# A change to a kernel

A Trainium2 kernel in raw Bass. Each change is traced through the code before it is run; then its result is given, and at the end why.

## The inputs

From the reference program:

~~~python
kernel_name = 'mk_adj_resnorm_d4_adj_r2_6e0825'
~~~

The reference program's inputs, by name, type and shape:

~~~text
x: float32 [8, 1024, 64]
adj: float32 [1024, 1024]
L0_gnn_H: float32 [1024, 64]
L0_gnn_W: float32 [64, 64]
L0_gnn_W_ind: float32 [64, 64]
L0_gnn_a_node: float32 [64]
L0_gnn_a_gn: float32 [64]
L0_gnn_a_ge: float32 [64]
L0_gnn_fcW: float32 [64, 128]
L0_gnn_fcb: float32 [128]
L0_gnn_av: float32 [128]
L1_gnn_Wh: float32 [8, 64, 128]
L1_gnn_bh: float32 [8, 128]
L1_gnn_W_out: float32 [1024, 64]
L1_gnn_b_out: float32 [64]
L2_gnn_intervention_value: float32 [1, 64]
L2_gnn_W1: float32 [64, 128]
L2_gnn_b1: float32 [64]
L2_gnn_W2: float32 [64, 64]
L2_gnn_b2: float32 [64]
L3_gnn_W: float32 [64, 64]
L3_gnn_a: float32 [128]
~~~

## The kernel

This version passes the check below. Parts that the changes do not touch are left out, as marked.

~~~python
from contextlib import ExitStack
import numpy as np
import concourse.bass as bass
from concourse import mybir
F32 = mybir.dt.float32
F16 = mybir.dt.float16
BF16 = mybir.dt.bfloat16
I32 = mybir.dt.int32
ACT = mybir.ActivationFunctionType
ALU = mybir.AluOpType
AX = mybir.AxisListType
P = 128
B, N, D = 8, 1024, 64
NT = N // P
HEADS, HID = 8, 128
E = 64
HALF = 512
NEG = -1.0e30
LOWEST = -3.0e38
SPLIT = 4096.0
# ... lines 21 to 23 left out
FREE = 1
class Mem:
    def __init__(self, nc, ctx, tag=""):
        self.nc, self.ctx, self.tag, self.sems = nc, ctx, tag, []
    def sb(self, name, shape, dt=F32):
        return self.ctx.enter_context(self.nc.sbuf_tensor(self.tag + name, shape, dt))
    def ps(self, name, shape, dt=F32):
        return self.ctx.enter_context(self.nc.psum_tensor(self.tag + name, shape, dt))
    def sem(self, name):
        if not self.sems:
            self.ctx.callback(self.clear)
        self.sems.append(self.nc.alloc_semaphore(self.tag + name))
        return self.sems[-1]
# ... lines 37 to 39 left out
def cols(i, width=P):
    return slice(i * width, (i + 1) * width)
def apart(eng, c):
    eng.sem_inc(c["passed"], 1)
def make_constants(nc, c):
    with ExitStack() as ctx:
        m = Mem(nc, ctx)
        zeroed = m.sem("ident_zeroed")
# ... lines 48 to 50 left out
            def _(pool):
                pool.memset(c["ident"][:, :], 0.0).then_inc(zeroed, 1)
                pool.wait_ge(zeroed, 1)
                pool.affine_select(out=c["ident"][:, :], in_=c["ident"][:, :], compare_op=ALU.not_equal, fill=1.0,
                                   base=0, pattern=[[-1, P]], channel_multiplier=1).then_inc(built, 1)
                pool.wait_ge(built, 1)
                pool.tensor_copy(c["ident16"][:, :], c["ident"][:, :]).then_inc(built, 1)
                pool.wait_ge(built, 2)
# ... lines 59 to 63 left out
            def _(sp):
                for dst, src in pairs:
                    sp.dma_start(dst, src).then_inc(loaded, 16)
                sp.wait_ge(loaded, 16 * len(pairs))
def layer_norm(nc, X, tag, pairs=(), out=None):
    CH = 4
    with ExitStack() as ctx:
# ... lines 71 to 77 left out
        S = {k: m.sem("ln_" + k + tag) for k in ("sum", "mean", "centred", "centred_pool", "squared", "square_sum",
                                                 "var", "std", "rstd", "done", "done_pool", "stored")}
# ... lines 80 to 86 left out
        DVE, POOL = slice(0, GD), slice(GD, G)
        with nc.Block() as block:
# ... lines 89 to 103 left out
            def _(dve):
# ... lines 105 to 123 left out
                def scale(k):
# ... lines 125 to 138 left out
            def _(pool):
# ... lines 140 to 143 left out
                def scale(k):
# ... lines 145 to 154 left out
            def _(act):
                for k in range(CH + 1):
                    if k < CH:
                        act.wait_ge(S["centred"], k + 1)
                        act.wait_ge(S["centred_pool"], k + 1)
                        act.activation(sq[:, k, :, :], rows(k, slice(0, G)), ACT.Square).then_inc(S["squared"], 1)
                    if k:
                        act.wait_ge(S["var"], k)
                        act.activation(std[:, k - 1, :], var[:, k - 1, :], ACT.Sqrt).then_inc(S["std"], 1)
def l0_prepare(nc, w, X, st):
    LANES = 2
    with ExitStack() as ctx:
        m = Mem(nc, ctx)
        W2 = m.sb("W2", [D, 2 * D])
        WT2 = m.sb("WT2", [D, 2 * D])
        wvec = m.sb("wvec", [D, 3])
        ones = m.sb("ones0", [P, P])
# ... lines 172 to 193 left out
        def each_lane(eng, steps, ahead=()):
            def pair(b, last=False):
# ... lines 196 to 209 left out
        S = {k: m.sem("l0_" + k) for k in (
            "projected", "projected_n", "projected_c", "projected_g", "ht_copied", "slope", "lrelu", "h_copied", "masked", "nmax", "alpha_exp", "alpha_inv", "alpha", "alphaT_ps",
            "alphaT", "agg_ps", "agg", "agg_exp", "agg_relu", "he", "edge_ps", "q", "Tse", "beta_t", "beta32",
            "beta_hi", "beta", "se_ps", "c_lg", "c_max", "c_sub", "c_exp", "c_sum", "c_inv", "c_ready",
            "cT_ps", "batch")}
        c_stored = [m.sem(f"l0_c_stored{l}") for l in range(LANES)]
        with nc.Block() as block:
# ... lines 217 to 239 left out
            def _(dve):
# ... lines 241 to 275 left out
                def agg(b, l):
# ... lines 277 to 279 left out
                    pairs = psN_[l][:, HALF:HALF + E].rearrange("p (j i) -> p j i", i=2)
# ... lines 281 to 300 left out
                def coef_logits(b, l):
# ... lines 302 to 309 left out
                    dve.tensor_tensor(out=alT_[l][:, :, :], in0=alT_[l][:, :, :],
                                      in1=cst_[l][:, 0, :].unsqueeze(2).broadcast_to([P, NT, E]),
                                      op=ALU.subtract).then_inc(S["c_sub"], 1)
                def coef_scale(b, l):
# ... lines 314 to 317 left out
                    dve.reciprocal(cst_[l][:, 1, :], cst_[l][:, 0, :]).then_inc(S["c_inv"], 1)
# ... lines 319 to 324 left out
            def _(act):
                act.sem_inc(S["beta_t"], LANES)
                act.sem_inc(S["batch"], LANES)
                for l in range(LANES):
                    act.sem_inc(c_stored[l], 16)
                def slope(b, l):
                    act.wait_ge(S["projected_n"], b + 1)
                    act.activation(lg_[l][:, :], psN_[l][:, :], ACT.Copy, scale=0.2).then_inc(S["slope"], 1)
# ... lines 333 to 351 left out
                def edge_tanh(b, l):
                    act.wait_ge(S["edge_ps"], b + 1)
                    act.activation(small_[l][:, 4:5], psN_[l][:, 0:1], ACT.Copy, scale=0.5).then_inc(S["q"], 1)
# ... lines 355 to 364 left out
                def copy_coefs(b, l):
                    act.wait_ge(S["cT_ps"], b + 1)
                    act.wait_ge(c_stored[l], 8 * (b - l) + 16)
                    act.activation(cT_[l][:, :], psN_[l][0:E, :], ACT.Copy).then_inc(S["batch"], 1)
# ... lines 369 to 371 left out
            def _(pe):
                pe.sem_inc(S["projected_g"], LANES)
                ident = st["ident"]
# ... lines 375 to 404 left out
                def alpha(b, l):
                    pe.wait_ge(S["alpha"], b + 1)
                    apart(pe, st)
                    for t in range(NT):
                        last = pe.transpose(psN_[l][:, cols(t, E)], al_[l][0:E, cols(t)], ident[0:E, 0:E])
# ... lines 410 to 424 left out
                def coefs(b, l):
                    pe.wait_ge(S["c_ready"], b + 1)
                    apart(pe, st)
                    for t in range(NT):
                        last = pe.transpose(psN_[l][0:E, cols(t)], alT_[l][:, t, :], ident[:, :])
                    last.then_inc(S["cT_ps"], 1)
                each_lane(pe, [project_nodes, project_gate, alpha, agg, edge, edge_score, project_ht, project_h, coefs],
                          ahead=(project_ht, project_h))
def l0_industry(nc, w, st, adjT, IND):
    PARTS = 4
    with ExitStack() as ctx:
        m = Mem(nc, ctx)
        xT = m.sb("xTi", [D, B, N])
# ... lines 438 to 443 stand in the diff
        psI = [m.ps(f"psI{i}", [P, B, D]) for i in range(2)]
        w_loaded, x_loaded = m.sem("ind_w_loaded"), [m.sem(f"ind_x_loaded{k}") for k in range(PARTS)]
        adj_loaded = [m.sem("adjrow_loaded0"), m.sem("adjrow_loaded1")]
# ... lines 447 to 452 stand in the diff
                sp.dma_start(Wi[:, :], w["Wind"]).then_inc(w_loaded, 16)
                for k in range(PARTS):
                    sp.dma_start(xT[:, cols(k, B // PARTS), :], w["xT"][:, cols(k, B // PARTS), :])\
                        .then_inc(x_loaded[k], 16)
                sp.dma_start(adjT[:, :, :], w["adjT"]).then_inc(adjT_loaded, 16)
                for t in range(NT):
# ... lines 459 to 464 stand in the diff
                    dve.wait_ge(adj_loaded[t % 2], 16 * (t // 2 + 1))
                    dve.tensor_scalar(out=st["neg"][:, t, :], in0=adj[:, t % 2, :], scalar1=0.0, scalar2=NEG,
                                      op0=ALU.is_equal, op1=ALU.mult).then_inc(deg_part, 1)
                    dve.tensor_reduce(out=deg[:, t:t + 1], in_=adj[:, t % 2, :], axis=AX.X, op=ALU.add)\
                        .then_inc(deg_part, 1)
                dve.wait_ge(deg_part, 2 * NT)
# ... lines 471 to 473 left out
                dve.reciprocal(rdeg[:, :], deg[:, :]).then_inc(deg_ready, 1)
            @block.tensor
            def _(pe):
# ... lines 477 to 485 left out
                pe.wait_ge(adjT_loaded, 16)
                pe.wait_ge(y_ready, B)
                for t in range(NT):
                    if t >= 2:
                        pe.wait_ge(ind_ready, t - 1)
                    for j in range(NT):
                        last = pe.matmul(psI[t % 2][:, :, :], adjT[:, j, cols(t)], Y[:, j, :, :],
# ... lines 493 to 495 left out
            def _(act):
                for b in range(B):
                    act.wait_ge(y_ps, b + 1)
                    act.activation(Y[:, :, b, :], psY[b % 2][:, :, :], ACT.Copy).then_inc(y_ready, 1)
                act.wait_ge(deg_ready, 1)
                for t in range(NT):
                    act.wait_ge(ind_ps, t + 1)
                    act.activation(IND[:, t, :, :], psI[t % 2][:, :, :], ACT.Copy, scale=rdeg[:, t:t + 1])\
                        .then_inc(ind_ready, 1)
def l0_edges(nc, st, gT, y):
# ... lines 506 to 508 left out
    with ExitStack() as ctx:
# ... lines 510 to 518 left out
        sel = m.sem("sel_step")
        c_loaded = [m.sem(f"edge_c_loaded{k}") for k in range(RING)]
        S = {k: m.sem("edge_" + k) for k in ("beta", "v", "relu", "exp", "elu", "y", "summed", "g")}
# ... lines 522 to 664 left out
def l0_combine(nc, w, st, X, IND, gT):
    LANES = 2
    with ExitStack() as ctx:
# ... lines 668 to 681 left out
        S = {k: m.sem("comb_" + k) for k in ("ind", "g", "tr", "indT", "fc1", "fc2", "tanh1", "tanh2", "t", "diff", "w", "w1",
                                             "gN", "d", "d2", "d3", "x")}
# ... lines 684 to 689 left out
        with nc.Block() as block:
            @block.sync
            def _(sp):
                sp.dma_start(X[:, :, :, :], w["x"]).then_inc(x_loaded, 16)
            @block.tensor
            def _(pe):
# ... lines 696 to 700 left out
                def turn(b, l):
                    pe.wait_ge(S["ind"], b + 1)
                    pe.wait_ge(S["g"], b + 1)
                    pe.wait_ge(S["tanh2"], b + 1)
                    apart(pe, st)
                    for t in range(NT):
                        pe.transpose(psF[l][0:D, cols(t)], indb[l][:, t, :], st["ident"][:, :])
                        last = pe.transpose(psGn[l][:, t, :], gb[l][:, cols(t)], st["ident"][0:D, 0:D])
                    last.then_inc(S["tr"], 1)
# ... lines 710 to 742 left out
            def _(dve):
# ... lines 744 to 748 left out
                def subtract(b, l):
# ... lines 750 to 769 left out
                def add_x(b, l):
                    dve.wait_ge(x_loaded, 16)
                    dve.wait_ge(S["d3"], b + 1)
                    dve.tensor_tensor(out=X[:, :, b, :], in0=X[:, :, b, :], in1=d[l][:, :, :], op=ALU.add)\
                        .then_inc(S["x"], 1)
                each_lane(dve, [stage_industry, copy_g, subtract, subtract_tanh, to_sigmoid, weigh, add_g, add_x])
def layer0(nc, w, c, X):
    with ExitStack() as ctx:
# ... lines 778 to 780 left out
        with ExitStack() as inner:
            mi = Mem(nc, inner)
            adjT = mi.sb("adjT0", [P, NT, N])
# ... lines 784 to 790 left out
        st["crows"] = nc.dram_tensor("coef_rows", [B * E, N], F32).ap()
# ... lines 792 to 796 left out
BIAS, SCALE_P, SCALE_N, WOUT = HID, HID + 1, HID + 2, HID + 3
WLIN = WOUT + D
SLOPE = 0.01
def l1_prepare(nc, w, c, X, st):
    with ExitStack() as ctx:
# ... lines 802 to 809 left out
        psC = m.ps("psC", [P, D])
        psX = [m.ps(f"psX{i}", [P, N], F16) for i in range(2)]
        S = {k: m.sem("l1p_" + k) for k in ("x_hi", "x_lo", "m_ps", "m_abs", "m_max", "pow2", "inv", "scale", "ms",
                                            "m_hi", "m_lo", "mask", "bb", "w_ps", "lin", "xt_ps", "xt_act", "xt_dve")}
# ... lines 814 to 863 left out
            def _(pool):
                pool.wait_ge(S["m_abs"], 2)
                pool.partition_all_reduce(top[:, 1, :], top[:, 0, :], P, bass.bass_isa.ReduceOp.max)\
                    .then_inc(S["m_max"], 1)
                pool.wait_ge(S["lin"], 1)
                pool.tensor_copy(st["H2"][:, :, :, :].rearrange("p t b f -> p (t b) f"),
                                 lin[:, :].unsqueeze(1).broadcast_to([P, NT * B, D])).then_inc(S["mask"], 1)
# ... lines 871 to 893 left out
            def _(act):
                act.wait_ge(S["m_ps"], 1)
                act.activation(Ms[:, :, :], psM[:, :, :], ACT.Abs).then_inc(S["m_abs"], 1)
                for b in range(B):
                    act.wait_ge(S["xt_ps"], b + 1)
                    act.activation(st["XT1"][D:P, b, :], psX[b % 2][0:D, :], ACT.Copy).then_inc(S["xt_act"], 1)
                    act.activation(st["XT1"][0:D, b, :], psX[b % 2][0:D, :], ACT.Copy).then_inc(S["xt_act"], 1)
def l1_heads(nc, c, st):
    U = B * HEADS
    RING = 4
    with ExitStack() as ctx:
# ... lines 905 to 930 left out
        S = {k: m.sem("l1_" + k) for k in (
            "scales", "weights", "g_ps", "g_hi", "g_lo", "gt_ps", "gt", "scores", "masked", "bias", "exps", "hi", "lo",
            "o_ps", "rinv32", "rinv_hi", "rinv", "r_ps", "r_copied", "o_scaled", "y_ps", "y", "h2_ps", "h2")}
# ... lines 934 to 947 left out
        with nc.Block() as block:
            @block.sync
            def _(sp):
                def turn(u, t, first=False):
# ... lines 952 to 967 left out
            def _(pool):
                def low(u, t, first=False):
                    g, half, r = NT * u + t, t // 4, t % 4
                    pool.wait_ge(S["hi"], g + 1)
                    if not first or half:
                        pool.wait_ge(lo_turned[r], 16 * (2 * u + half))
                    pool.tensor_tensor(out=Ln[:, r, :], in0=Z[:, r, :], in1=Hn[:, r, :], op=ALU.subtract)\
                        .then_inc(S["lo"], 1)
# ... lines 976 to 982 left out
                    pool.tensor_copy(TW[q][:, :], tab[:, u % HEADS, :]).then_inc(S["weights"], 1)
# ... lines 984 to 1097 left out
            def _(act):
# ... lines 1099 to 1103 left out
                def high(u, t, early=False):
                    g, half, r = NT * u + t, t // 4, t % 4
                    act.wait_ge(S["exps"], g + 1)
                    if not early:
                        act.wait_ge(S["lo"], g - 3)
                        act.wait_ge(hi_turned[r], 16 * (2 * u + half))
                    act.activation(Hn[:, r, :], Z[:, r, :], ACT.Copy).then_inc(S["hi"], 1)
                def g_high(u):
                    act.wait_ge(S["g_ps"], u + 1)
                    act.activation(gg[:, :, 0:D], psG[:, :].rearrange("p (t f) -> p t f", f=D), ACT.Copy,
                                   scale=1.0 / SPLIT).then_inc(S["g_hi"], 1)
                def relu(i, q, early=False):
                    act.wait_ge(S["y_ps"], i + 1)
                    if not early:
                        act.wait_ge(S["h2_ps"], i)
                    act.activation(yr[:, :], psY[:, :], ACT.Relu, bias=TW[q][:, BIAS:BIAS + 1], scale=1.0 - SLOPE)\
                        .then_inc(S["y"], 1)
# ... lines 1121 to 1144 left out
            def _(dve):
# ... lines 1146 to 1154 left out
                def bias(u, q, t):
# ... lines 1156 to 1186 left out
                def scale(i, early=False):
# ... lines 1188 to 1237 left out
def l1_output(nc, c, X, H2, bout):
    with ExitStack() as ctx:
        m = Mem(nc, ctx, "out_")
        neg, ident = c["neg"], c["ident"]
# ... lines 1242 to 1244 left out
        sc = m.sb("sc", [P, 4])
# ... lines 1246 to 1249 left out
            def _(act):
                h = H2[:, :, :, :].rearrange("p (k t) b f -> p k (t b f)", k=4)
                for k in range(4):
                    act.activation(Z[:, k, :], h[:, k, :], ACT.Abs).then_inc(absd, 1)
            @block.gpsimd
            def _(pool):
                pool.wait_ge(part_max, 5)
                pool.partition_all_reduce(top[:, 1:2], top[:, 0:1], P, bass.bass_isa.ReduceOp.max).then_inc(all_max, 1)
# ... lines 1258 to 1296 left out
        psE = [m.ps(f"psE{i}", [P, HALF]) for i in range(2)]
# ... lines 1298 to 1300 left out
        S = {k: m.sem(k) for k in (
            "h_hi", "h_lo", "xt_ps", "xt", "xg", "scores", "masked", "bias", "exps", "transposed", "hi", "lo",
            "o_ps", "ot", "on_ps", "rinv", "o1", "o2", "o3", "x")}
# ... lines 1304 to 1309 left out
        with nc.Block() as block:
            @block.gpsimd
            def _(pool):
                def add_x(i, b, half):
                    pool.wait_ge(S["o3"], i + 1)
                    dst = X[:, 4 * half:4 * half + 4, b, :]
                    pool.tensor_tensor(out=dst, in0=dst, in1=o3[:, :, :], op=ALU.add).then_inc(S["x"], 1)
# ... lines 1317 to 1325 left out
            def _(pe):
                def turn(b, q):
                    pe.wait_ge(S["h_lo"], b + 1)
                    for t in range(NT):
                        last = pe.transpose(psB16[:, cols(t)], HP[q][:, t, :], c["ident16"][:, :])
                    last.then_inc(S["xt_ps"], 1)
# ... lines 1332 to 1405 left out
            def _(act):
                def copy_turned(b, q):
                    act.wait_ge(S["xt_ps"], b + 1)
                    act.activation(XG[q][:, :], psB16, ACT.Copy).then_inc(S["xg"], 1)
                def exps(b, q, t):
                    act.wait_ge(S["bias"], NT * b + t + 1)
                    act.activation(Z[:, t % 4, :], Z[:, t % 4, :], ACT.Exp, bias=nb[:, t % 4:t % 4 + 1],
                                   scale=sc[:, 2:3], accum_out=rs[q][:, t:t + 1]).then_inc(S["exps"], 1)
                def high(b, t, first=False):
                    g = NT * b + t
                    half = t // 4
                    if t % 4 == 0 and not first:
                        act.wait_ge(S["o_ps"], 2 * b + half - 1)
                    for k in range(2):
                        act.wait_ge(S["transposed"], 2 * g + k + 1)
                        act.activation(EH[half][:, 4 * k:4 * k + 4, cols(t % 4)],
                                       psE[k][:, :].rearrange("p (j n) -> p j n", n=P), ACT.Copy).then_inc(S["hi"], 1)
                def copy_output(i, early=False):
# ... lines 1424 to 1426 left out
                    act.activation(OT[:, :], psA[:, :], ACT.Copy).then_inc(S["ot"], 1)
# ... lines 1428 to 1445 left out
            def _(dve):
                def split(b, q):
# ... lines 1448 to 1452 left out
                    dve.scalar_tensor_tensor(out=HP[q][:, :, D:2 * D], in0=h, scalar=sc[:, 0:1],
                                             in1=HP[q][:, :, 0:D], op0=ALU.mult, op1=ALU.subtract).then_inc(S["h_lo"], 1)
# ... lines 1455 to 1466 left out
                def bias(b, t):
                    dve.wait_ge(S["masked"], NT * b + t + 1)
                    dve.tensor_scalar(out=nb[:, t % 4:t % 4 + 1], in0=mx[:, t % 4:t % 4 + 1], scalar1=sc[:, 3:4],
                                      scalar2=LN_PEAK, op0=ALU.mult, op1=ALU.add).then_inc(S["bias"], 1)
                def low(b, t, between=None):
                    g = NT * b + t
                    half = t // 4
                    for k in range(2):
                        if k and between:
                            bias(between[0], between[2])
                        dve.wait_ge(S["hi"], 2 * g + k + 1)
                        dve.tensor_tensor(out=EL[half][:, 4 * k:4 * k + 4, cols(t % 4)],
                                          in0=psE[k][:, :].rearrange("p (j n) -> p j n", n=P),
                                          in1=EH[half][:, 4 * k:4 * k + 4, cols(t % 4)],
                                          op=ALU.subtract).then_inc(S["lo"], 1)
                def normalise(i, q, half):
                    dve.wait_ge(S["exps"], 4 * i + 4)
                    dve.reciprocal(rinv[:, :], rs[q][:, 4 * half:4 * half + 4]).then_inc(S["rinv"], 1)
# ... lines 1485 to 1489 left out
                def finish(i):
# ... lines 1491 to 1495 left out
                    dve.wait_ge(S["x"], i + FREE)
# ... lines 1497 to 1523 left out
                for t in range(2):
                    mask(0, 0, t)
                    bias(0, t)
# ... lines 1527 to 1530 left out
def layer1_weights(m, w):
    o = {"WhT": m.sb("WhT", [P, HEADS, 2, D]), "bh": m.sb("bh", [P, HEADS]), "bout": m.sb("bout", [P, D]),
         "tab": m.sb("tab", [P, HEADS, TAB])}
    pairs = [(o["tab"][:, :, WOUT:WOUT + D], w["Wout"]), (o["bh"][:, :], w["bh"]),
             (o["bout"][:, :], w["bout"].partition_broadcast(P))]
    for k in range(2):
        pairs += [(o["WhT"][:, :, k, :], w["WhT"]), (o["tab"][k * D:k * D + D, :, 0:HID], w["Wh"])]
    return o, pairs
def layer1(nc, w, c, X):
    with ExitStack() as ctx:
        m = Mem(nc, ctx)
        H2 = m.sb("H2", [P, NT, B, D])
        with ExitStack() as inner:
            mi = Mem(nc, inner)
            st = dict(c, H2=H2, XT1=mi.sb("XT1", [P, B, N], F16), XT2=mi.sb("XT2", [P, B, N], F16),
                      XP=mi.sb("XP", [P, NT, B, 2 * D], F16), M12=mi.sb("M12", [P, HEADS, D], F16),
                      tab=w["l1"]["tab"])
            l1_prepare(nc, w, c, X, st)
# ... lines 1549 to 1665 stand in the diff
    R = D + 1
    with ExitStack() as ctx:
        m = Mem(nc, ctx, "add_")
        neg, ident = c["neg"], c["ident"]
        Xb = [m.sb(f"Xb{q}", [P, NT, D]) for q in range(2)]
        Tb = [m.sb(f"Tb{q}", [D, N]) for q in range(2)]
# ... lines 1672 to 1684 left out
        psS = [m.ps(f"psT{i}", [P, N]) for i in range(2)]
        psE = [m.ps(f"psU{i}", [P, HALF]) for i in range(2)]
        psA = m.ps("psO", [R, HALF])
        psV = m.ps("psV", [P, HALF])
        psN = psV[:, 0:4 * R].rearrange("p (t r) -> p t r", r=R)
        S = {k: m.sem("at_" + k) for k in (
            "ones", "t_ps", "t", "v_ps", "v", "e1_ps", "e1", "e2_ps", "masked", "na", "bias", "relu",
            "joined", "exps", "transposed", "ev0", "ev1", "o_ps", "ot", "on_ps", "rinv", "o1", "o2", "oexp", "o3", "x")}
        staged = [m.sem(f"at_staged{q}") for q in range(2)]
# ... lines 1694 to 1701 left out
        def later(b, q, t, ahead, last=False):
            t = t + ahead
            return (b, q, t) if t < NT else None if last else (b + 1, 1 - q, t - NT)
        with nc.Block() as block:
            @block.sync
            def _(sp):
                def stage(b, q):
                    sp.dma_start(Xb[q][:, :, :], X[:, :, bass.ds(b, 1), :].squeeze(2)).then_inc(staged[q], 16)
                def unit(b, q, first=False, ending=False, last=False):
                    if not ending:
                        sp.wait_ge(S["t_ps"], 2 * b + 2)
                        apart(sp, c)
                        stage(b + 2, q)
                stage(0, 0)
                stage(1, 1)
                phases(sp, unit)
            @block.gpsimd
            def _(pool):
                def join(b, q, t):
                    g = NT * b + t
                    pool.wait_ge(S["relu"], g + 1)
                    pool.tensor_tensor(out=Z[:, t, :], in0=Z[:, t, :], in1=up[:, t % 2, :], op=ALU.add)\
                        .then_inc(S["joined"], 1)
                def add_x(b):
                    pool.wait_ge(S["o3"], b + 1)
                    pool.tensor_tensor(out=X[:, :, b, :], in0=X[:, :, b, :], in1=o2[:, :, :], op=ALU.add)\
                        .then_inc(S["x"], 1)
# ... lines 1729 to 1735 left out
                pool.sem_inc(S["x"], FREE)
                for q in range(2):
                    pool.memset(Hb[q][:, :, D:R], 1.0).then_inc(S["ones"], 1)
# ... lines 1739 to 1743 left out
            def _(pe):
# ... lines 1745 to 1762 left out
                def prepare_v(b, q):
                    for t in range(NT):
                        last = pe.matmul(psV[:, cols(t, D)], Tb[q][:, cols(t)], W3T[:, :], start=True, stop=True)
                    last.then_inc(S["v_ps"], 1)
                def transpose(b, t, first=False):
                    g = NT * b + t
                    pe.wait_ge(S["exps"], g + 1)
                    for k in range(2):
                        if not (first and t == 0):
                            pe.wait_ge(S[f"ev{k}"], g)
                        for j in range(4):
                            end = pe.transpose(psE[k][:, cols(j)], Z[:, t, cols(4 * k + j)], ident[:, :])
                        end.then_inc(S["transposed"], 1)
# ... lines 1776 to 1789 left out
                def turn(i):
                    pe.wait_ge(S["ot"], i + 1)
                    for t in range(4):
                        last = pe.transpose(psN[:, t, :], OT[:, cols(t)], ident[0:R, 0:R])
                    last.then_inc(S["on_ps"], 1)
# ... lines 1795 to 1845 left out
            def _(act):
# ... lines 1847 to 1853 left out
                def rise(b, q, t, early=False):
# ... lines 1855 to 1858 left out
                    act.activation(up[:, t % 2, :], Z[:, t, :], ACT.Relu, bias=e1[q][:, t:t + 1],
                                   scale=(1.0 - SLOPE) / SLOPE).then_inc(S["relu"], 1)
# ... lines 1861 to 1895 left out
            def _(dve):
# ... lines 1897 to 1918 left out
                def bias(b, q, half, early=False):
# ... lines 1920 to 1922 left out
                    if not early:
                        dve.wait_ge(S["bias"], i)
                    apart(dve, c)
                    dve.scalar_tensor_tensor(out=na[:, :], in0=mx[:, r], scalar=-(1.0 - SLOPE) / SLOPE, in1=e1[q][:, r],
                                             op0=ALU.mult, op1=ALU.subtract).then_inc(S["na"], 1)
                    dve.wait_ge(S["na"], i + 1)
                    dve.scalar_tensor_tensor(out=nb[:, r], in0=na[:, :], scalar=0.0, in1=mx[:, r],
                                             op0=ALU.min, op1=ALU.subtract).then_inc(S["bias"], 1)
# ... lines 1931 to 1937 left out
                def normalise(i, half):
                    dve.wait_ge(S["on_ps"], i + 1)
                    dve.reciprocal(ri[:, :], psN[:, :, D]).then_inc(S["rinv"], 1)
# ... lines 1941 to 1944 left out
                def finish(b):
                    dve.wait_ge(S["oexp"], b + 1)
                    dve.tensor_scalar(out=oe[:, :, :], in0=oe[:, :, :], scalar1=1.0, scalar2=-1.0, op0=ALU.min,
                                      op1=ALU.add).then_inc(S["o2"], 1)
                    dve.wait_ge(S["o2"], b + 1)
                    dve.wait_ge(S["x"], b + FREE)
                    apart(dve, c)
                    dve.scalar_tensor_tensor(out=o2[:, :, :], in0=o[:, :, :], scalar=0.0, in1=oe[:, :, :],
                                             op0=ALU.max, op1=ALU.add).then_inc(S["o3"], 1)
                def unit(b, q, first=False, ending=False, last=False):
                    for t in range(NT):
# ... lines 1956 to 1969 left out
                        if t == 4 and not ending:
                            dve.wait_ge(S["relu"], NT * (b + 1))
# ... lines 1972 to 1995 left out
def layer3(nc, w, c, X):
    with ExitStack() as ctx:
# ... lines 1998 to 2001 left out
        with ExitStack() as inner:
            mi = Mem(nc, inner)
            psA = mi.ps("psA3", [D, 2, P])
            ones, rep, a_ps, done = (mi.sem("l3_" + k) for k in ("ones", "rep", "a_ps", "a"))
            with nc.Block() as block:
                @block.vector
                def _(dve):
                    dve.memset(a3b[:, :, :], 1.0).then_inc(ones, 1)
                    dve.wait_ge(ones, 1)
                    for k in range(2):
                        dve.tensor_scalar(out=a3b[:, k, :], in0=a3b[:, k, :], scalar1=a3[:, k:k + 1], scalar2=None,
                                          op0=ALU.mult).then_inc(rep, 1)
                    dve.wait_ge(a_ps, 1)
                    for k in range(2):
                        dve.tensor_copy(A[k][:, :], psA[:, k, :]).then_inc(done, 1)
                @block.tensor
                def _(pe):
                    pe.wait_ge(rep, 2)
                    for k in range(2):
                        last = pe.matmul(psA[:, k, :], W3[:, :], a3b[:, k, :], start=True, stop=True)
                    last.then_inc(a_ps, 1)
        l3_attention(nc, c, X, W3T, A)
LAYERS = {0: layer0, 1: layer1, 2: layer2, 3: layer3}
WEIGHTS = {1: layer1_weights, 2: layer2_weights, 3: layer3_weights}
def build(nc, w, out, layers=(0, 1, 2, 3)):
    with ExitStack() as ctx:
        m = Mem(nc, ctx)
        X = m.sb("X", [P, NT, B, D])
        c = {"ident": m.sb("ident", [P, P]), "ident16": m.sb("ident16", [P, P], F16),
# ... lines 2031 to 2037 stand in the diff
            with ExitStack() as own:
                w[f"l{n}"], pairs = WEIGHTS[n](Mem(nc, own), w)
                layer_norm(nc, X, f"_{last}", pairs)
                LAYERS[n](nc, w, c, X)
        layer_norm(nc, X, f"_{layers[-1]}", out=out)
def host_layout(v):
    x, adj, H = v["x"], v["adj"], v["L0_gnn_H"]
    tiles = lambda a: a.reshape(NT, P, *a.shape[1:])
    return {
# ... lines 2047 to 2049 left out
        "adjT": tiles(adj.T).transpose(1, 0, 2),
        "H": tiles(H).transpose(1, 0, 2),
        "HT": H.T,
        "W0": v["L0_gnn_W"], "W0T": v["L0_gnn_W"].T, "Wind": v["L0_gnn_W_ind"],
        "a_node": v["L0_gnn_a_node"][:, None], "a_gn": v["L0_gnn_a_gn"][:, None], "a_ge": v["L0_gnn_a_ge"][:, None],
        "fcW": v["L0_gnn_fcW"], "fcb": v["L0_gnn_fcb"][:, None], "av": v["L0_gnn_av"][:, None],
        "Wh": v["L1_gnn_Wh"].transpose(1, 0, 2),
        "WhT": v["L1_gnn_Wh"].transpose(2, 0, 1),
        "bh": v["L1_gnn_bh"].T,
        "Wout": v["L1_gnn_W_out"].reshape(HEADS, HID, D).transpose(1, 0, 2),
# ... lines 2060 to 2066 stand in the diff
    import concourse.bacc as bacc
    from concourse.bass_utils import run_bass_kernel_spmd
    nc = bacc.Bacc("TRN2", target_bir_lowering=False, num_devices=1)
    arrays, w = {}, {}
    for name, a in host_layout({k: np.asarray(v) for k, v in inputs.items()}).items():
        a = np.ascontiguousarray(a)
        arrays["in_" + name] = a
        w[name] = nc.dram_tensor("in_" + name, a.shape, mybir.dt.from_np(a.dtype), kind="ExternalInput").ap()
    out = nc.dram_tensor("out_x", [P, NT, B, D], F32, kind="ExternalOutput").ap()
# ... lines 2076 to 2079 left out
~~~

## The check

Each version is built for the chip and then run in the instruction-level simulator with its race detector on. The run must end, and the outputs must be finite and agree with the reference within bounds. A version can fail by a data race, a semaphore race, a deadlock, NaN or inf, wrong values, a read of memory that it has not written, or a refusal by the build. The simulator fills memory that was never written with NaN and refuses most reads of bytes that still belong to an earlier tile.

## Change 1, to the kernel above

~~~diff
--- before.py
+++ after.py
@@ -438,6 +438,7 @@
         Wi = m.sb("Wi", [D, D])
         Y = m.sb("Yi", [P, NT, B, D])
         adj = m.sb("adjn", [P, 2, N])
+        adjH = m.sb("adjH", [P, NT, N], F16)
         deg = m.sb("deg", [P, NT])
         rdeg = m.sb("rdeg", [P, NT])
         psY = [m.ps(f"psY{i}", [P, NT, D]) for i in range(2)]
@@ -447,6 +448,7 @@
         adjT_loaded = m.sem("adjT_loaded")
         y_ps, y_ready, ind_ps, ind_ready = (m.sem("ind_" + k) for k in ("y_ps", "y", "ps", "ready"))
         deg_part, deg_ready = m.sem("deg_part"), m.sem("deg_ready")
+        adj_cast, adj_stored = m.sem("adj_cast"), m.sem("adj_stored")
         with nc.Block() as block:
             @block.sync
             def _(sp):
@@ -459,6 +461,14 @@
                     if t >= 2:
                         sp.wait_ge(deg_part, 2 * t - 2)
                     sp.dma_start(adj[:, t % 2, :], w["adj"][:, t, :]).then_inc(adj_loaded[t % 2], 16)
+                sp.wait_ge(adj_cast, NT)
+                sp.dma_start(w["adjT16"].rearrange("p (t n) -> p t n", n=N), adjH[:, :, :]).then_inc(adj_stored, 16)
+                sp.wait_ge(adj_stored, 16)
+            @block.gpsimd
+            def _(pool):
+                pool.wait_ge(adjT_loaded, 16)
+                for t in range(NT):
+                    pool.tensor_copy(adjH[:, t, :], adjT[:, t, :]).then_inc(adj_cast, 1)
             @block.vector
             def _(dve):
                 for t in range(NT):
@@ -1549,117 +1559,228 @@
             l1_heads(nc, c, st)
         l1_output(nc, c, X, H2, w["l1"]["bout"])
 def layer2_weights(m, w):
-    o = {k: m.sb(k, shape) for k, shape in (("adjT2", [P, NT, N]), ("W1a", [P, P]), ("W1b", [P, P]), ("W2b", [P, P]),
+    o = {k: m.sb(k, shape) for k, shape in (("W1a", [P, P]), ("W1b", [P, P]), ("W2b", [P, P]), ("W2n", [P, P]),
                                             ("b1", [P, 1]), ("b2", [P, 1]), ("b2r", [P, 2, D]), ("iv", [1, B, D]))}
+    o["adj16"] = m.sb("adj16", [P, NT, N], F16)
     pairs = [(o["iv"][:, b, :], w["iv"]) for b in range(B)]
     for k in range(2):
         blk = slice(k * D, k * D + D)
         pairs += [(o["W1a"][blk, blk], w["W1T"][0:D, :]), (o["W1b"][blk, blk], w["W1T"][D:2 * D, :]),
-                  (o["W2b"][blk, blk], w["W2T"]), (o["b1"][blk, :], w["b1"]), (o["b2"][blk, :], w["b2"]),
-                  (o["b2r"][:, k, :], w["b2row"].partition_broadcast(P))]
-    return o, pairs + [(o["adjT2"][:, :, :], w["adjT"])]
+                  (o["W2b"][blk, blk], w["W2T"]), (o["W2n"][blk, blk], w["W2"]), (o["b1"][blk, :], w["b1"]),
+                  (o["b2"][blk, :], w["b2"]), (o["b2r"][:, k, :], w["b2row"].partition_broadcast(P))]
+    return o, pairs + [(o["adj16"][:, :, :], w["adjT16"].rearrange("p (t n) -> p t n", n=N))]
 def layer2(nc, w, c, X):
     STEPS, PAIRS = 3, B // 2
+    LAST = PAIRS * (STEPS - 1)
+    ALL = PAIRS * STEPS
     with ExitStack() as ctx:
         m = Mem(nc, ctx)
         o = w["l2"]
-        adjT, b1, b2, b2r = o["adjT2"], o["b1"], o["b2"], o["b2r"]
-        W1a, W1b, W2 = o["W1a"], o["W1b"], o["W2b"]
+        adj16, b1, b2, b2r = o["adj16"], o["b1"], o["b2"], o["b2r"]
+        W1a, W1b, W2, W2n = o["W1a"], o["W1b"], o["W2b"], o["W2n"]
+        W12 = m.sb("W12", [P, P])
+        b12 = m.sb("b12", [P, 1])
+        ones = m.sb("ones2", [P, P])
         V = m.sb("V", [P, NT, B, D])
-        VT = m.sb("VT", [P, PAIRS, N])
+        VH = m.sb("VH", [P, PAIRS, NT, P], F16)
+        VL = m.sb("VL", [P, PAIRS, NT, P], F16)
+        HT = m.sb("HT", [P, PAIRS, N])
         EF = m.sb("EF", [P, N])
-        HT = m.sb("HT", [P, N])
-        psE, psH, psT, psN = (m.ps(k, [P, N]) for k in ("psE2", "psH2", "psT2", "psN2"))
-        zeroed, copied, started = m.sem("l2_zeroed"), m.sem("l2_copied"), m.sem("l2_started")
-        S = {k: m.sem("l2_" + k) for k in ("vt0_ps", "vt0", "eff_ps", "eff", "h_ps", "h", "v_ps", "vt", "v")}
+        peak = m.sb("peak2", [P, PAIRS])
+        bound = m.sb("bound2", [P, PAIRS, 2])
+        sc = m.sb("sc2", [P, PAIRS])
+        unsc = m.sb("unsc2", [P, PAIRS])
+        psE, psH, psN = (m.ps(k, [P, N]) for k in ("psE2", "psH2", "psN2"))
+        psC = m.ps("psC2", [P, P])
+        S = {k: m.sem("l2_" + k) for k in (
+            "zeroed", "copied", "started", "peak", "c_ps", "bound", "pow2", "unsc", "sc", "hi", "lo", "w_ps", "w12", "b12",
+            "vt_ps", "vt", "eff_ps", "eff", "h_ps", "h", "v_ps", "v", "x")}
+        def both(p):
+            return slice(2 * p, 2 * p + 2)
         with nc.Block() as block:
             @block.gpsimd
             def _(pool):
-                for n, k in enumerate((W1a, W1b, W2)):
-                    pool.memset(k[0:D, D:P], 0.0).then_inc(zeroed, 1)
-                    pool.wait_ge(zeroed, 2 * n + 1)
-                    pool.memset(k[D:P, 0:D], 0.0).then_inc(zeroed, 1)
-                    pool.wait_ge(zeroed, 2 * n + 2)
+                for n, k in enumerate((W1a, W1b, W2, W2n)):
+                    pool.memset(k[0:D, D:P], 0.0).then_inc(S["zeroed"], 1)
+                    pool.wait_ge(S["zeroed"], 2 * n + 1)
+                    pool.memset(k[D:P, 0:D], 0.0).then_inc(S["zeroed"], 1)
+                    pool.wait_ge(S["zeroed"], 2 * n + 2)
+                pool.memset(ones[:, :], 1.0).then_inc(S["zeroed"], 1)
+                pool.wait_ge(S["zeroed"], 9)
             @block.vector
             def _(dve):
-                dve.sem_inc(S["v"], FREE)
-                for p in range(PAIRS):
-                    pair = slice(2 * p, 2 * p + 2)
-                    dve.tensor_copy(V[:, :, pair, :], X[:, :, pair, :]).then_inc(copied, 1)
-                    dve.wait_ge(copied, p + 1)
-                    dve.tensor_copy(V[0:1, 0, pair, :], o["iv"][:, pair, :]).then_inc(started, 1)
-                for p in range(PAIRS):
-                    dve.wait_ge(S["vt0_ps"], p + 1)
-                    dve.tensor_copy(VT[:, p, :], (psE, psH, psT, psN)[p][:, :]).then_inc(S["vt0"], 1)
-                with dve.Fori(0, STEPS) as s:
-                    for p in range(PAIRS):
-                        i = PAIRS * s + p
-                        dve.wait_ge(S["v_ps"], i + 1 + FREE)
-                        dve.tensor_scalar(out=VT[:, p, :], in0=psT[:, :], scalar1=b2[:, 0:1], scalar2=None, op0=ALU.add)\
-                            .then_inc(S["vt"], 1)
-                        dve.tensor_tensor(out=V[:, :, 2 * p:2 * p + 2, :].rearrange("p t b f -> p t (b f)"),
-                                          in0=psN[:, :].rearrange("p (t c) -> p t c", c=P),
-                                          in1=b2r[:, :, :].rearrange("p b f -> p (b f)").unsqueeze(1)
-                                          .broadcast_to([P, NT, P]), op=ALU.add).then_inc(S["v"], 1)
-                dve.wait_ge(S["v"], STEPS * PAIRS + FREE)
-                dve.tensor_tensor(out=X[:, :, :, :].rearrange("p t b f -> p (t b f)"),
-                                  in0=X[:, :, :, :].rearrange("p t b f -> p (t b f)"),
-                                  in1=V[:, :, :, :].rearrange("p t b f -> p (t b f)"), op=ALU.add).then_inc(copied, 1)
+                def start(p):
+                    dve.tensor_copy(V[:, :, both(p), :], X[:, :, both(p), :]).then_inc(S["copied"], 1)
+                    dve.wait_ge(S["copied"], p + 1)
+                    dve.tensor_copy(V[0:1, 0, both(p), :], o["iv"][:, both(p), :]).then_inc(S["started"], 1)
+                    dve.wait_ge(S["started"], p + 1)
+                def find_peak(p):
+                    dve.tensor_reduce(out=peak[:, p:p + 1], in_=V[:, :, both(p), :], axis=AX.XYZ, op=ALU.max,
+                                      apply_absolute_value=True).then_inc(S["peak"], 1)
+                def find_scale(n):
+                    p = n % PAIRS
+                    dve.wait_ge(S["c_ps"], n + 1)
+                    dve.tensor_scalar(out=bound[:, p, 0:1], in0=psC[:, 2 * p:2 * p + 1], scalar1=2.0 ** -40, scalar2=None,
+                                      op0=ALU.max).then_inc(S["bound"], 1)
+                    dve.wait_ge(S["bound"], n + 1)
+                    dve.tensor_scalar(out=bound[:, p, 1:2].bitcast(I32), in0=bound[:, p, 0:1].bitcast(I32),
+                                      scalar1=0x7F800000, scalar2=None, op0=ALU.bitwise_and).then_inc(S["pow2"], 1)
+                    dve.wait_ge(S["pow2"], n + 1)
+                    dve.tensor_scalar(out=unsc[:, p:p + 1], in0=bound[:, p, 1:2], scalar1=2.0 ** -14, scalar2=None,
+                                      op0=ALU.mult).then_inc(S["unsc"], 1)
+                    dve.wait_ge(S["unsc"], n + 1)
+                    dve.reciprocal(sc[:, p:p + 1], unsc[:, p:p + 1]).then_inc(S["sc"], 1)
+                def low(n):
+                    p = n % PAIRS
+                    dve.wait_ge(S["hi"], n + 1)
+                    dve.scalar_tensor_tensor(out=VL[:, p, :, :].rearrange("p t (b f) -> p t b f", f=D),
+                                             in0=V[:, :, both(p), :], scalar=sc[:, p:p + 1],
+                                             in1=VH[:, p, :, :].rearrange("p t (b f) -> p t b f", f=D),
+                                             op0=ALU.mult, op1=ALU.subtract).then_inc(S["lo"], 1)
+                def add_bias(i):
+                    p = i % PAIRS
+                    dve.wait_ge(S["v_ps"], i + 1)
+                    dve.tensor_tensor(out=V[:, :, both(p), :].rearrange("p t b f -> p t (b f)"),
+                                      in0=psN[:, :].rearrange("p (t c) -> p t c", c=P),
+                                      in1=b2r[:, :, :].rearrange("p b f -> p (b f)").unsqueeze(1)
+                                      .broadcast_to([P, NT, P]), op=ALU.add).then_inc(S["v"], 1)
+                    dve.wait_ge(S["v"], i + 1)
+                def add_x(p):
+                    dve.tensor_tensor(out=X[:, :, both(p), :], in0=X[:, :, both(p), :], in1=V[:, :, both(p), :],
+                                      op=ALU.add).then_inc(S["x"], 1)
+                for p in range(2):
+                    start(p)
+                    find_peak(p)
+                find_scale(0)
+                low(0)
+                start(2)
+                find_peak(2)
+                find_scale(1)
+                low(1)
+                start(3)
+                find_peak(3)
+                dve.wait_ge(S["w_ps"], 1)
+                dve.tensor_copy(W12[:, :], psE[:, 0:P]).then_inc(S["w12"], 1)
+                dve.tensor_tensor(out=b12[:, :], in0=psE[:, P:P + 1], in1=b1[:, :], op=ALU.add).then_inc(S["b12"], 1)
+                for n in (2, 3):
+                    find_scale(n)
+                    low(n)
+                for i in range(ALL):
+                    add_bias(i)
+                    if i < LAST:
+                        find_peak(i % PAIRS)
+                        find_scale(i + PAIRS)
+                        low(i + PAIRS)
+                    else:
+                        add_x(i % PAIRS)
+                dve.wait_ge(S["x"], PAIRS)
             @block.tensor
             def _(pe):
-                pe.sem_inc(S["v_ps"], FREE)
-                for p in range(PAIRS):
-                    pe.wait_ge(started, p + 1)
-                    for t in range(NT):
-                        last = pe.transpose((psE, psH, psT, psN)[p][:, cols(t)],
-                                            V[:, t, 2 * p:2 * p + 2, :].rearrange("p b f -> p (b f)"), c["ident"][:, :])
-                    last.then_inc(S["vt0_ps"], 1)
-                pe.wait_ge(S["vt0"], PAIRS)
-                pe.wait_ge(zeroed, 6)
-                def effects(s, p):
-                    i = PAIRS * s + p
-                    pe.wait_ge(S["eff"], i + FREE)
+                def turn(p):
+                    pe.wait_ge(S["started"], p + 1)
+                    if p >= 2:
+                        pe.wait_ge(S["vt"], p - 1)
+                    for t in range(NT):
+                        last = pe.transpose((psH, psN)[p % 2][:, cols(t)],
+                                            V[:, t, both(p), :].rearrange("p b f -> p (b f)"), c["ident"][:, :])
+                    last.then_inc(S["vt_ps"], 1)
+                def weights():
+                    pe.matmul(psE[:, 0:P], W2n[:, :], W1a[:, :], start=True, stop=True)
+                    pe.matmul(psE[:, P:P + 2], W1a[:, :], b2[:, 0:1].broadcast_to([P, 2]), start=True, stop=True)\
+                        .then_inc(S["w_ps"], 1)
+                def sum_peaks(n):
+                    p = n % PAIRS
+                    pe.wait_ge(S["peak"], n + 1)
+                    pe.matmul(psC[:, 2 * p:2 * p + 2], ones[:, :], peak[:, p:p + 1].broadcast_to([P, 2]),
+                              start=True, stop=True).then_inc(S["c_ps"], 1)
+                def effects(i):
+                    p = i % PAIRS
+                    if i:
+                        pe.wait_ge(S["eff"], i)
+                    pe.wait_ge(S["lo"], i + 1)
                     for j in range(NT):
-                        for hf in range(2):
-                            last = pe.matmul(psE[:, cols(hf, HALF)],
-                                             V[:, j, 2 * p:2 * p + 2, :].rearrange("p b f -> p (b f)"),
-                                             adjT[:, j, cols(hf, HALF)], start=(j == 0), stop=(j == NT - 1))
+                        for v in (VH, VL):
+                            for hf in range(2):
+                                last = pe.matmul(psE[:, cols(hf, HALF)], v[:, p, j, :], adj16[:, j, cols(hf, HALF)],
+                                                 start=(j == 0 and v is VH), stop=(j == NT - 1 and v is VL))
                     last.then_inc(S["eff_ps"], 1)
-                def update(s, p):
-                    i = PAIRS * s + p
-                    pe.wait_ge(S["eff"], i + 1 + FREE)
+                def update(i):
+                    p = i % PAIRS
+                    if i:
+                        pe.wait_ge(S["h"], i)
+                    if i < PAIRS:
+                        pe.wait_ge(S["vt"], PAIRS)
                     for hf in range(2):
-                        pe.matmul(psH[:, cols(hf, HALF)], W1a[:, :], VT[:, p, cols(hf, HALF)], start=True, stop=False)
+                        pe.matmul(psH[:, cols(hf, HALF)], (W12 if i >= PAIRS else W1a)[:, :], HT[:, p, cols(hf, HALF)],
+                                  start=True, stop=False)
+                    pe.wait_ge(S["eff"], i + 1)
+                    for hf in range(2):
                         last = pe.matmul(psH[:, cols(hf, HALF)], W1b[:, :], EF[:, cols(hf, HALF)], start=False, stop=True)
                     last.then_inc(S["h_ps"], 1)
-                def output(s, p):
-                    i = PAIRS * s + p
+                def output(i):
                     pe.wait_ge(S["h"], i + 1)
-                    pe.wait_ge(S["v"], i + FREE)
-                    for hf in range(2):
-                        pe.matmul(psT[:, cols(hf, HALF)], W2[:, :], HT[:, cols(hf, HALF)], start=True, stop=True)
-                    for t in range(NT):
-                        last = pe.matmul(psN[:, cols(t)], HT[:, cols(t)], W2[:, :], start=True, stop=True)
+                    if i:
+                        pe.wait_ge(S["v"], i)
+                    for t in range(NT):
+                        last = pe.matmul(psN[:, cols(t)], HT[:, i % PAIRS, cols(t)], W2[:, :], start=True, stop=True)
                     last.then_inc(S["v_ps"], 1)
-                with pe.Fori(0, STEPS) as s:
-                    pe.wait_ge(S["v"], PAIRS * s + FREE)
-                    effects(s, 0)
-                    for p in range(PAIRS):
-                        update(s, p)
-                        if p + 1 < PAIRS:
-                            effects(s, p + 1)
-                        output(s, p)
+                pe.wait_ge(S["zeroed"], 9)
+                turn(0)
+                turn(1)
+                sum_peaks(0)
+                turn(2)
+                sum_peaks(1)
+                weights()
+                turn(3)
+                pe.wait_ge(S["w12"], 1)
+                pe.wait_ge(S["b12"], 1)
+                effects(0)
+                sum_peaks(2)
+                sum_peaks(3)
+                for i in range(ALL):
+                    update(i)
+                    if 1 <= i <= LAST:
+                        sum_peaks(i - 1 + PAIRS)
+                    if i + 1 < ALL:
+                        effects(i + 1)
+                    output(i)
             @block.scalar
             def _(act):
-                act.sem_inc(S["eff"], FREE)
-                with act.Fori(0, STEPS) as s:
-                    for p in range(PAIRS):
-                        i = PAIRS * s + p
-                        act.wait_ge(S["eff_ps"], i + 1)
-                        act.activation(EF[:, :], psE[:, :], ACT.Copy).then_inc(S["eff"], 1)
-                        act.wait_ge(S["h_ps"], i + 1)
-                        act.wait_ge(S["v_ps"], i + FREE)
-                        act.activation(HT[:, :], psH[:, :], ACT.Relu, bias=b1[:, 0:1]).then_inc(S["h"], 1)
+                def copy_turned(p):
+                    act.wait_ge(S["vt_ps"], p + 1)
+                    act.activation(HT[:, p, :], (psH, psN)[p % 2][:, :], ACT.Copy).then_inc(S["vt"], 1)
+                def high(n):
+                    p = n % PAIRS
+                    act.wait_ge(S["sc"], n + 1)
+                    act.activation(VH[:, p, :, :].rearrange("p t (b f) -> p t b f", f=D), V[:, :, both(p), :], ACT.Copy,
+                                   scale=sc[:, p:p + 1]).then_inc(S["hi"], 1)
+                def copy_effects(i):
+                    act.wait_ge(S["eff_ps"], i + 1)
+                    if i:
+                        act.wait_ge(S["h_ps"], i)
+                    act.activation(EF[:, :], psE[:, :], ACT.Copy, scale=unsc[:, i % PAIRS:i % PAIRS + 1])\
+                        .then_inc(S["eff"], 1)
+                def relu(i):
+                    act.wait_ge(S["h_ps"], i + 1)
+                    if i >= PAIRS:
+                        act.wait_ge(S["v_ps"], i - PAIRS + 1)
+                    act.activation(HT[:, i % PAIRS, :], psH[:, :], ACT.Relu, bias=(b12 if i >= PAIRS else b1)[:, 0:1])\
+                        .then_inc(S["h"], 1)
+                copy_turned(0)
+                copy_turned(1)
+                high(0)
+                copy_turned(2)
+                high(1)
+                copy_turned(3)
+                copy_effects(0)
+                high(2)
+                high(3)
+                relu(0)
+                for i in range(1, ALL):
+                    copy_effects(i)
+                    relu(i)
+                    if i <= LAST:
+                        high(i - 1 + PAIRS)
 def l3_attention(nc, c, X, W3T, A):
     AHEAD = 5
     SLOPE = 0.2
@@ -2031,7 +2152,7 @@
              "built": m.sem("ident_built"), "passed": m.sem("passed"),
              "neg": m.sb("neg", [P, NT, N], BF16)}
         make_constants(nc, c)
-        w = dict(w)
+        w = dict(w, adjT16=nc.dram_tensor("adjT16", [P, NT * N], F16).ap())
         with ExitStack() as first:
             LAYERS[layers[0]](nc, w, c, X)
         for last, n in zip(layers, layers[1:]):
@@ -2060,7 +2181,7 @@
         "bout": v["L1_gnn_b_out"][None, :],
         "iv": v["L2_gnn_intervention_value"],
         "W1T": v["L2_gnn_W1"].T, "b1": v["L2_gnn_b1"][:, None],
-        "W2T": v["L2_gnn_W2"].T, "b2": v["L2_gnn_b2"][:, None], "b2row": v["L2_gnn_b2"][None, :],
+        "W2T": v["L2_gnn_W2"].T, "W2": v["L2_gnn_W2"], "b2": v["L2_gnn_b2"][:, None], "b2row": v["L2_gnn_b2"][None, :],
         "W3": v["L3_gnn_W"], "W3T": v["L3_gnn_W"].T, "a3": v["L3_gnn_a"].reshape(2, D).T,
     }
 def kernel(**inputs):
~~~

### Trace

1. The diff, hunk by hunk.
- `l0_industry`: adds `adjH` F16 [P,8,1024], 16 KiB per partition, with semaphores `adj_cast` and `adj_stored`. A gpsimd block casts `adjT`, and sync stores it to DRAM `adjT16`.
- `layer2_weights`: drops `adjT2` (32 KiB), adds `adj16` (16 KiB) and `W2n`.
- `layer2`: the three steps are unrolled into 12 indices. V is split into scaled F16 `VH` and `VL`. `HT` is kept per pair. `W12` and `b12` replace the turned state. PSUM holds `psE`, `psH`, `psN` and `psC`.
- `build`: declares DRAM `adjT16` [P, 8192] F16.
- Host: adds `W2`.

2. Is `adj16` filled from finished bytes? Pool waits `adjT_loaded` 16, then makes eight copies, each incrementing `adj_cast`. Sync waits for 8 (`NT`), stores, and waits `adj_stored` 16 before its block ends. So `adjH` lives until the store has landed. Layer 2's weight pairs are loaded later, through `layer_norm`'s `pairs`. Both DRAM views are "p (t n) -> p t n", so the layout is that of `w["adjT"]`. The cast is exact for a 0/1 adjacency; `setup_inputs` is not printed, and a weighted adjacency would be rounded to F16.

3. Space. PSUM: three [P,1024] F32 tensors take 2 banks each, plus one for `psC`, giving 7 of 8. Layer 2 SBUF is about X 16, neg 16, adj16 16, V 16, VH 8, VL 8, HT 16 and EF 4 KiB, with small tiles: near 105 KiB. In `l0_industry` the visible tiles are X 16, neg 16, adjT 32, xT 32, Y 16, adj 8 and adjH 16. `IND` is allocated in left-out lines, so the total cannot be formed.

4. Is the algebra right? The old update was W1a.T @ VT, with VT = W2.T @ HT + b2. `pe.matmul(psE[:, 0:P], W2n, W1a)` gives W2n.T @ W1a. With W2n holding untransposed W2 blocks and W1a holding W1T blocks, that is the stationary operand for the product W1·W2. The second matmul gives W1·b2, and DVE adds `b1`. The first four updates use `W1a` on the turned V in `HT[:, p]`, which includes the intervention row. Later ones use `W12` on the previous Relu output. The old loop did not reapply the intervention, so the values agree.

5. Can F16 overflow? S is the sum of 128 partition peaks, so S is at least max |V|. `pow2` is the power of two at or below S, and `sc` = 2^14/pow2. Then |V·sc| < 2^15 = 32768, inside F16. The remainder is at most about 8 to 16. `unsc` undoes the scale exactly. The floor 2^-40 prevents division by zero. `VH` and `VL` together keep about 22 bits, so precision holds.

6. Off-diagonal blocks and `ones`. Pool counts 2 per n for n = 0..3, then 9 with `ones`. PE waits `zeroed` 9 before its first instruction. This closes the read of unwritten memory for W1a, W1b, W2b, W2n and ones. `W12` is written whole.

7. Start-up by hand.
- DVE does start 0, peak 0, start 1, peak 1 and waits `c_ps` 1. PE does turn 0, turn 1, then `sum_peaks(0)` with `peak` 1. DVE sets `sc` 1. ACT has done copies 0 and 1, then `high(0)`; DVE does `low(0)`.
- start 2 gives `started` 3. PE turn 2 also needs `vt` 1. `sum_peaks(1)` follows, then `weights()`.
- ACT copies turn 2 and does `high(1)`. DVE does `low(1)`, start 3 and peak 3. It meets `w_ps` 1, sets `w12` and `b12`, then waits `c_ps` 3.
- PE does turn 3 (`started` 4, `vt` 2), waits `w12` and `b12`, does `effects(0)` (`lo` 1), then `sum_peaks(2)` and `(3)`. ACT does copy 3, `copy_effects(0)`, `high(2)`, `high(3)` and `relu(0)`. No cycle appears.

8. Middle and last trips.
- i = 1: `update(1)` needs `h` 1 and `eff` 2. `sum_peaks(4)` needs `peak` 5, made after `v_ps` 1 from `output(0)`. `effects(2)` needs `lo` 3, already made. ACT `high(4)` follows `relu(1)`, whose `h_ps` 2 precedes `sum_peaks(4)`.
- i = 8: `sum_peaks(11)` is the last. DVE peaks run for i = 0..7, so n = 4..11; ACT's `high` covers the same. At i = 10, `effects(11)` needs `lo` 12, which exists. Every wait is reachable.

9. Buffer reuse.
- `EF`: ACT waits `h_ps` i before rewriting.
- `HT[p]`: `relu(i)` waits `h_ps` i+1, and for i ≥ 4 `v_ps` i-3, so `update` and `output` have both read it.
- `psE` waits `eff` i; `psH` waits `h` i, and for the first four also `vt` 4; `psN` waits `v` i. `psE` as weight scratch is released by `w12` and `b12`.
- `V[p]`: `add_bias(i)` follows `low(i)`, which waited `hi`, so ACT has read V. Afterwards `dve.wait_ge(S["v"], i + 1)` orders the peak read.
- `unsc[p]`: rewriting it needs `v_ps` i+1, hence `h` i+1 and `eff` i+1, so `copy_effects(i)` has finished.
- `b12` on ACT: `relu(4)` waits `h_ps` 5, from a PE that had waited `b12`.

10. Same-engine reads after writes on DVE. The chain bound, pow2, unsc has a wait after each write. The `sc` read in `low` is covered through `hi`. `started` is waited before the peak. The Trainium skill's page on VectorE says its DRAIN does not make such a read safe; here semaphores do.

11. Does anything touch `psC` at once? `sum_peaks(1)` follows turn 2, whose `started` 3 comes after `find_scale(0)`. From n = 4 on, each `peak` count follows the previous `find_scale`. But `sum_peaks(2)` and `sum_peaks(3)` stand back to back: `peak` 4 is already set, and `c_ps` 3 releases DVE's read of column 4 while PE may write columns 6:8. The bytes are disjoint, and `start=True` clears only bits, so values survive. Both lie in one bank, though. The skill's PSUM page says a TensorE write beside a VectorE read of one bank and quadrant raises a collision. Nothing orders this pair, so a detector working by bank would object; one working by bytes would not.

12. Accumulation groups. `effects` starts only at j = 0 with `VH`, once per half, and each half is its own bank. `update` starts with W1a or W12 and closes with W1b, so both groups keep their bits. The two `weights` groups share a bank, but each is a single matmul.

13. Weighing. No byte is read unordered or unwritten, the counts close on all 12 trips, and the algebra holds. The riskiest new access is DVE's `psC[:, 4:5]` read beside `sum_peaks(3)`: its bytes are closed by `dve.wait_ge(S["c_ps"], n + 1)`, its bank is closed by nothing. The forecast is a pass, with a bank conflict the main rival and space in layer 0 the lesser one.

Verdict before the run: it passes the check (chance of passing: 62 in 100).

### Result

The version failed with a data race.

~~~text
PsumBankConflict: PSUM bank conflict (core 0): DVE READ(psC2) and the earlier PE WRITE(psC2) both use PSUM bank 6, partitions 0-31, and nothing orders them: the earlier instruction is PE instruction #10824 and engine DVE is only synchronized with PE instructions through #10823.
Prior Instruction I-8833 :  PE Matmult wait:S[l2_peak]>=4 out=[dt.float32@psC2_set+6:[[128, 128], [1, 2]]] in=[dt.float32@peak2_set+3:[[4, 128], [0, 2]], dt.float32@ones2_set:[[128, 128], [1, 128]]] start_tensor_calc=True stop_tensor_calc=True tile_size=(128, 128) tile_position=(0, 0)  update:S[l2_c_ps]++1
Current Instruction I-8600 : DVE TensorScalarPtr wait:S[l2_c_ps]>=3 out=[dt.float32@bound2_set+4:[[8, 128], [1, 1]]] in=[dt.float32@psC2_set+4:[[128, 128], [1, 1]], 0.0000000000009094947017729282] op0=AluOpType.max reverse0=False op1=AluOpType.bypass reverse1=False apply_transpose=False is_tensor_scalar_addr=False is_scalar_tensor_tensor=False is_tensor_tensor_scan=False negate_second_output=False  update:S[l2_bound]++1
  F
~~~

## Trying a fix

Step 11 found this: the message's DVE read at psC2+4, released by `l2_c_ps` >= 3, is `find_scale(2)`; the PE write at +6 is `sum_peaks(3)`. Before each sum, PE needs the previous read's `bound` count, which cures every trip in one place.

~~~diff
--- before.py
+++ after.py
@@ -1692,4 +1692,6 @@
                     p = n % PAIRS
                     pe.wait_ge(S["peak"], n + 1)
+                    if n:
+                        pe.wait_ge(S["bound"], n)
                     pe.matmul(psC[:, 2 * p:2 * p + 2], ones[:, :], peak[:, p:p + 1].broadcast_to([P, 2]),
                               start=True, stop=True).then_inc(S["c_ps"], 1)
~~~

`bound` n is raised by the instruction that reads `psC` for n - 1, so no sum starts beside that read. No cycle appears: before `sum_peaks(3)`, `find_scale(2)` needs only `c_ps` 3, already issued. The next `bound` count follows the next `c_ps`, hence the new wait. The other PSUM reuses traced in layer 2 are ordered. What remains is numerical error or a later fault, since the run stopped inside layer 2. Chance of passing: 88 in 100.

The patched version passed the check.

The run confirms that ordering the sums behind `bound` clears the conflict, and the outputs agree; the patched version was not run on a chip. The patch cures the fault and gives up the overlap of `sum_peaks(3)` with the read of n = 2. At the other n from 1 on, its wait repeats order already there. A wait for `c_ps` 4 in `find_scale(2)` would be another place to mend.

## Why change 1 failed

Two engines' accesses to PSUM must be ordered by bank and quadrant, not by bytes; the checker applies this rule, and the Trainium skill's page on PSUM states it. Before the change layer 2 had no `psC`. On a chip the same page gives `PSUM_COLLISION` even for disjoint columns, with mostly wrong data for colliding readers. Whether the two accesses overlap in time there was not tried.

The trace in hindsight. Step 11 found the exact pair and the missing order. It stops short in its last clause, "a detector working by bank would object; one working by bytes would not." That left the checker's rule open, although the PSUM rule just cited there goes by bank and quadrant.

Step 13 then weighed the case by bytes: "No byte is read unordered". The line that it named, `dve.wait_ge(S["c_ps"], n + 1)`, orders the read behind `sum_peaks(2)` and says nothing about `sum_peaks(3)`. The missing order was plain from the printed calls and should have outranked everything else.

On recount the deciding points of steps 3, 8 and 11 hold: 7 PSUM banks, 12 trips, `lo` 12 before `effects(11)`, and the order of `sum_peaks(1)` and of n from 4 on. The patched version passes with the rest of the change as it stood.

To carry over. When a change lets two engines use one PSUM bank, check each access of one against every access of the other by bank and quadrant, reads against reads included. Disjoint columns are no protection, and a wait for the producer's own count does not hold back its next write.
